# Rotary sine product and the query/key norm floor: fewer VectorE instructions, with the floor moved to GpSimd and the rotation semaphore recounted

A Trainium2 kernel in raw Bass, reviewed for correctness before it was run.

## The reference

~~~python
import numpy as np
import jax
import jax.numpy as jnp
def _softmax(x, axis=-1):
    return jax.nn.softmax(x, axis=axis)
def _gelu(x):
    return jax.nn.gelu(x, approximate=True)
def _silu(x):
    return jax.nn.silu(x)
def _sigmoid(x):
    return jax.nn.sigmoid(x)
def _layernorm(x, axis=-1, eps=1e-05):
    m = jnp.mean(x, axis=axis, keepdims=True)
    v = jnp.var(x, axis=axis, keepdims=True)
    return (x - m) / jnp.sqrt(v + eps)
def _scatter_add(tgt, idx, src, axis=0):
    return tgt.at[idx].add(src)
def _segment_sum(src, seg, n):
    return jax.ops.segment_sum(src, seg, n)
kernel_name = 'mk_macaron_d1_jaxref_r8_7745a9'
def setup_inputs(seed: int=0):
    np.random.seed(seed)
    _w = jnp.asarray
    def _L0_attn_setup():
        import jax, jax.numpy as jnp
        import numpy as np
        BASE_THETA = 0.5
        K_DOP = 0.2
        K_NOR = 0.15
        K_SERO = 0.1
        DIM = 128
        key = jax.random.key(seed)
        ks = jax.random.split(key, 9)
        scale = 1.0 / np.sqrt(DIM)
        x = jax.random.normal(ks[0], (2, 256, DIM), dtype=jnp.float32)
        Wq = jax.random.normal(ks[1], (DIM, DIM), dtype=jnp.float32) * scale
        bq = jnp.zeros((DIM,), dtype=jnp.float32)
        Wk = jax.random.normal(ks[2], (DIM, DIM), dtype=jnp.float32) * scale
        bk = jnp.zeros((DIM,), dtype=jnp.float32)
        Wv = jax.random.normal(ks[3], (DIM, DIM), dtype=jnp.float32) * scale
        bv = jnp.zeros((DIM,), dtype=jnp.float32)
        Wo = jax.random.normal(ks[4], (DIM, DIM), dtype=jnp.float32) * scale
        bo = jnp.zeros((DIM,), dtype=jnp.float32)
        return {'x': x, 'Wq': Wq, 'bq': bq, 'Wk': Wk, 'bk': bk, 'Wv': Wv, 'bv': bv, 'Wo': Wo, 'bo': bo}
    _L0_attn_in = _L0_attn_setup()
    def _L0_ffn_setup():
        import jax, jax.numpy as jnp
        import numpy as np
        DIM = 128
        DEPTH = 2
        HEADS = 8
        DIM_HEAD = 64
        WINDOW = 64
        INNER = HEADS * DIM_HEAD
        HID = int(DIM * 4 * 2 / 3)
        B, N = (2, 1024)
        QK_SCALE = 8.0
        def shift_token(t):
            t1, t2 = jnp.split(t, 2, axis=-1)
            t2 = jnp.pad(t2, ((0, 0), (1, 0), (0, 0)))[:, :-1]
            return jnp.concatenate([t1, t2], axis=-1)
        def l2norm(t):
            return t / jnp.clip(jnp.linalg.norm(t, axis=-1, keepdims=True), 1e-12)
        def rotate_half(x):
            x1, x2 = jnp.split(x, 2, axis=-1)
            return jnp.concatenate([-x2, x1], axis=-1)
        def rotary_xpos(q, k):
            n = q.shape[-2]
            half_idx = jnp.arange(0, DIM_HEAD, 2, dtype=jnp.float32)
            inv_freq = 1.0 / 10000.0 ** (half_idx / DIM_HEAD)
            t = jnp.arange(n, dtype=jnp.float32)
            freqs = t[:, None] * inv_freq[None, :]
            freqs = jnp.concatenate([freqs, freqs], axis=-1)
            base = (half_idx + 0.4 * DIM_HEAD) / (1.4 * DIM_HEAD)
            power = (t - n // 2) / float(WINDOW // 2)
            scale = base[None, :] ** power[:, None]
            scale = jnp.concatenate([scale, scale], axis=-1)
            cos, sin = (jnp.cos(freqs), jnp.sin(freqs))
            q = q * cos * scale + rotate_half(q) * sin * scale
            k = k * cos / scale + rotate_half(k) * sin / scale
            return (q, k)
        def local_attention(q, k, v):
            b, h, n, d = q.shape
            w = n // WINDOW
            bq = q.reshape(b, h, w, WINDOW, d) * QK_SCALE
            bk = k.reshape(b, h, w, WINDOW, d)
            bv = v.reshape(b, h, w, WINDOW, d)
            def look_around(t):
                p = jnp.pad(t, ((0, 0), (0, 0), (1, 0), (0, 0), (0, 0)))
                return jnp.concatenate([p[:, :, :w], p[:, :, 1:]], axis=3)
            bk, bv = (look_around(bk), look_around(bv))
            bt = jnp.arange(n).reshape(w, WINDOW)
            btp = jnp.pad(bt, ((1, 0), (0, 0)), constant_values=-1)
            btk = jnp.concatenate([btp[:w], btp[1:]], axis=1)
            sim = jnp.einsum('bhwid,bhwjd->bhwij', bq, bk)
            i = bt[:, :, None]
            j = btk[:, None, :]
            mask = (i < j) | (i > j + WINDOW) | (j == -1)
            sim = jnp.where(mask, -jnp.finfo(sim.dtype).max, sim)
            attn = jax.nn.softmax(sim, axis=-1)
            out = jnp.einsum('bhwij,bhwjd->bhwid', attn, bv)
            return out.reshape(b, h, n, d)
        def _layer(x, wqkv, qs, ksc, wo, lg, lb, w1, b1, w2, b2):
            b, n, _ = x.shape
            h = shift_token(x)
            qkv = h @ wqkv
            q, k, v = jnp.split(qkv, 3, axis=-1)
            to_heads = lambda t: t.reshape(b, n, HEADS, DIM_HEAD).transpose(0, 2, 1, 3)
            q, k, v = (to_heads(q), to_heads(k), to_heads(v))
            q = l2norm(q) * qs
            k = l2norm(k) * ksc
            q, k = rotary_xpos(q, k)
            o = local_attention(q, k, v)
            o = o.transpose(0, 2, 1, 3).reshape(b, n, INNER)
            x = x + o @ wo
            h = shift_token(x)
            mu = h.mean(-1, keepdims=True)
            var = h.var(-1, keepdims=True)
            h = (h - mu) / jnp.sqrt(var + 1e-05) * lg + lb
            h = h @ w1 + b1
            a, g = jnp.split(h, 2, axis=-1)
            h = a * jax.nn.gelu(g, approximate=False)
            x = x + h @ w2 + b2
            return x
        key = jax.random.key(seed)
        ks = jax.random.split(key, 6)
        return {'x': jax.random.normal(ks[0], (B, N, DIM), jnp.float32), 'wqkv': jax.random.normal(ks[1], (DEPTH, DIM, 3 * INNER), jnp.float32) * 0.02, 'q_scale': jnp.ones((DEPTH, DIM_HEAD), jnp.float32), 'k_scale': jnp.ones((DEPTH, DIM_HEAD), jnp.float32), 'wo': jax.random.normal(ks[2], (DEPTH, INNER, DIM), jnp.float32) * 0.02, 'ln_g': jnp.ones((DEPTH, DIM), jnp.float32), 'ln_b': jnp.zeros((DEPTH, DIM), jnp.float32), 'w1': jax.random.normal(ks[3], (DEPTH, DIM, 2 * HID), jnp.float32) * 0.02, 'b1': jnp.zeros((DEPTH, 2 * HID), jnp.float32), 'w2': jax.random.normal(ks[4], (DEPTH, HID, DIM), jnp.float32) * 0.02, 'b2': jnp.zeros((DEPTH, DIM), jnp.float32)}
    _L0_ffn_in = _L0_ffn_setup()
    _d = {'L0_attn_x': _L0_attn_in['x'], 'L0_attn_Wq': _L0_attn_in['Wq'], 'L0_attn_bq': _L0_attn_in['bq'], 'L0_attn_Wk': _L0_attn_in['Wk'], 'L0_attn_bk': _L0_attn_in['bk'], 'L0_attn_Wv': _L0_attn_in['Wv'], 'L0_attn_bv': _L0_attn_in['bv'], 'L0_attn_Wo': _L0_attn_in['Wo'], 'L0_attn_bo': _L0_attn_in['bo'], 'L0_ffn_wqkv': _L0_ffn_in['wqkv'], 'L0_ffn_q_scale': _L0_ffn_in['q_scale'], 'L0_ffn_k_scale': _L0_ffn_in['k_scale'], 'L0_ffn_wo': _L0_ffn_in['wo'], 'L0_ffn_ln_g': _L0_ffn_in['ln_g'], 'L0_ffn_ln_b': _L0_ffn_in['ln_b'], 'L0_ffn_w1': _L0_ffn_in['w1'], 'L0_ffn_b1': _L0_ffn_in['b1'], 'L0_ffn_w2': _L0_ffn_in['w2'], 'L0_ffn_b2': _L0_ffn_in['b2']}
    _x0 = _d['L0_attn_x']
    _d['L0_attn_x'] = jax.random.normal(jax.random.fold_in(jax.random.key(seed), 1), (8, 1024, 128), dtype=_x0.dtype)
    del _x0
    return _d
def reference(L0_attn_x, L0_attn_Wq, L0_attn_bq, L0_attn_Wk, L0_attn_bk, L0_attn_Wv, L0_attn_bv, L0_attn_Wo, L0_attn_bo, L0_ffn_wqkv, L0_ffn_q_scale, L0_ffn_k_scale, L0_ffn_wo, L0_ffn_ln_g, L0_ffn_ln_b, L0_ffn_w1, L0_ffn_b1, L0_ffn_w2, L0_ffn_b2):
    def _L0_attn_ref(x, Wq, bq, Wk, bk, Wv, bv, Wo, bo):
        import jax, jax.numpy as jnp
        import numpy as np
        BASE_THETA = 0.5
        K_DOP = 0.2
        K_NOR = 0.15
        K_SERO = 0.1
        DIM = 128
        q = jnp.einsum('bsd,ed->bse', x, Wq) + bq
        k = jnp.einsum('bsd,ed->bse', x, Wk) + bk
        v = jnp.einsum('bsd,ed->bse', x, Wv) + bv
        qk = jnp.einsum('bsd,btd->bst', q, k)
        theta = BASE_THETA + K_DOP * jax.nn.sigmoid(qk) + K_NOR * jnp.tanh(qk) + K_SERO * jax.nn.relu(qk)
        attn = jax.nn.softmax(theta, axis=-1)
        out = jnp.einsum('bst,btd->bsd', attn, v)
        return jnp.einsum('bsd,ed->bse', out, Wo) + bo
    def _L0_ffn_ref(x, wqkv, q_scale, k_scale, wo, ln_g, ln_b, w1, b1, w2, b2):
        import jax, jax.numpy as jnp
        import numpy as np
        DIM = 128
        DEPTH = 2
        HEADS = 8
        DIM_HEAD = 64
        WINDOW = 64
        INNER = HEADS * DIM_HEAD
        HID = int(DIM * 4 * 2 / 3)
        B, N = (2, 1024)
        QK_SCALE = 8.0
        def shift_token(t):
            t1, t2 = jnp.split(t, 2, axis=-1)
            t2 = jnp.pad(t2, ((0, 0), (1, 0), (0, 0)))[:, :-1]
            return jnp.concatenate([t1, t2], axis=-1)
        def l2norm(t):
            return t / jnp.clip(jnp.linalg.norm(t, axis=-1, keepdims=True), 1e-12)
        def rotate_half(x):
            x1, x2 = jnp.split(x, 2, axis=-1)
            return jnp.concatenate([-x2, x1], axis=-1)
        def rotary_xpos(q, k):
            n = q.shape[-2]
            half_idx = jnp.arange(0, DIM_HEAD, 2, dtype=jnp.float32)
            inv_freq = 1.0 / 10000.0 ** (half_idx / DIM_HEAD)
            t = jnp.arange(n, dtype=jnp.float32)
            freqs = t[:, None] * inv_freq[None, :]
            freqs = jnp.concatenate([freqs, freqs], axis=-1)
            base = (half_idx + 0.4 * DIM_HEAD) / (1.4 * DIM_HEAD)
            power = (t - n // 2) / float(WINDOW // 2)
            scale = base[None, :] ** power[:, None]
            scale = jnp.concatenate([scale, scale], axis=-1)
            cos, sin = (jnp.cos(freqs), jnp.sin(freqs))
            q = q * cos * scale + rotate_half(q) * sin * scale
            k = k * cos / scale + rotate_half(k) * sin / scale
            return (q, k)
        def local_attention(q, k, v):
            b, h, n, d = q.shape
            w = n // WINDOW
            bq = q.reshape(b, h, w, WINDOW, d) * QK_SCALE
            bk = k.reshape(b, h, w, WINDOW, d)
            bv = v.reshape(b, h, w, WINDOW, d)
            def look_around(t):
                p = jnp.pad(t, ((0, 0), (0, 0), (1, 0), (0, 0), (0, 0)))
                return jnp.concatenate([p[:, :, :w], p[:, :, 1:]], axis=3)
            bk, bv = (look_around(bk), look_around(bv))
            bt = jnp.arange(n).reshape(w, WINDOW)
            btp = jnp.pad(bt, ((1, 0), (0, 0)), constant_values=-1)
            btk = jnp.concatenate([btp[:w], btp[1:]], axis=1)
            sim = jnp.einsum('bhwid,bhwjd->bhwij', bq, bk)
            i = bt[:, :, None]
            j = btk[:, None, :]
            mask = (i < j) | (i > j + WINDOW) | (j == -1)
            sim = jnp.where(mask, -jnp.finfo(sim.dtype).max, sim)
            attn = jax.nn.softmax(sim, axis=-1)
            out = jnp.einsum('bhwij,bhwjd->bhwid', attn, bv)
            return out.reshape(b, h, n, d)
        def _layer(x, wqkv, qs, ksc, wo, lg, lb, w1, b1, w2, b2):
            b, n, _ = x.shape
            h = shift_token(x)
            qkv = h @ wqkv
            q, k, v = jnp.split(qkv, 3, axis=-1)
            to_heads = lambda t: t.reshape(b, n, HEADS, DIM_HEAD).transpose(0, 2, 1, 3)
            q, k, v = (to_heads(q), to_heads(k), to_heads(v))
            q = l2norm(q) * qs
            k = l2norm(k) * ksc
            q, k = rotary_xpos(q, k)
            o = local_attention(q, k, v)
            o = o.transpose(0, 2, 1, 3).reshape(b, n, INNER)
            x = x + o @ wo
            h = shift_token(x)
            mu = h.mean(-1, keepdims=True)
            var = h.var(-1, keepdims=True)
            h = (h - mu) / jnp.sqrt(var + 1e-05) * lg + lb
            h = h @ w1 + b1
            a, g = jnp.split(h, 2, axis=-1)
            h = a * jax.nn.gelu(g, approximate=False)
            x = x + h @ w2 + b2
            return x
        for l in range(DEPTH):
            x = _layer(x, wqkv[l], q_scale[l], k_scale[l], wo[l], ln_g[l], ln_b[l], w1[l], b1[l], w2[l], b2[l])
        return x
    x = L0_attn_x
    x = x + 0.5 * _L0_ffn_ref(_layernorm(x, axis=-1), L0_ffn_wqkv, L0_ffn_q_scale, L0_ffn_k_scale, L0_ffn_wo, L0_ffn_ln_g, L0_ffn_ln_b, L0_ffn_w1, L0_ffn_b1, L0_ffn_w2, L0_ffn_b2)
    x = x + _L0_attn_ref(_layernorm(x, axis=-1), L0_attn_Wq, L0_attn_bq, L0_attn_Wk, L0_attn_bk, L0_attn_Wv, L0_attn_bv, L0_attn_Wo, L0_attn_bo)
    x = x + 0.5 * _L0_ffn_ref(_layernorm(x, axis=-1), L0_ffn_wqkv, L0_ffn_q_scale, L0_ffn_k_scale, L0_ffn_wo, L0_ffn_ln_g, L0_ffn_ln_b, L0_ffn_w1, L0_ffn_b1, L0_ffn_w2, L0_ffn_b2)
    return x
_drawn_inputs = setup_inputs
def setup_inputs(seed=0):
    import zlib
    import numpy as np
    out = dict(_drawn_inputs(seed))
    spreads = {'L0_attn_bq': (0.0, 2.0),
     'L0_attn_bk': (0.0, 2.0),
     'L0_attn_bv': (0.0, 0.339),
     'L0_attn_bo': (0.0, 0.33),
     'L0_ffn_q_scale': (1.0, 0.6),
     'L0_ffn_k_scale': (1.0, 0.6),
     'L0_ffn_ln_g': (1.0, 0.6),
     'L0_ffn_ln_b': (0.0, 0.8),
     'L0_ffn_b1': (0.0, 0.8),
     'L0_ffn_b2': (0.0, 0.1)}
    factors = {'L0_ffn_wqkv': 3.281,
     'L0_ffn_wo': 3.283,
     'L0_ffn_w1': 5.334,
     'L0_ffn_w2': 5.244,
     'L0_attn_Wq': 2.806}
    for name, (base, spread) in spreads.items():
        noise = np.random.default_rng([zlib.crc32(name.encode()), seed]).standard_normal(out[name].shape)
        drawn = base * np.exp(spread * noise) if base else spread * noise
        out[name] = jnp.asarray(drawn.astype(out[name].dtype))
    for name, factor in factors.items():
        out[name] = (out[name] * factor).astype(out[name].dtype)
    return out
~~~

## The kernel before

This version passed the check below.

Parts that the change does not touch are left out, as marked.

~~~python
from contextlib import ExitStack
import numpy as np
import concourse.bass as bass
from concourse import mybir
F32 = mybir.dt.float32
BF16 = mybir.dt.bfloat16
ACT = mybir.ActivationFunctionType
ALU = mybir.AluOpType
AX_X = mybir.AxisListType.X
P = 128
HEADS, DH, WIN = 8, 64, 64
INNER = HEADS * DH
HALF = P // 2
DEPTH = 2
LAYERS = 2 * DEPTH
HID = int(P * 4 * 2 / 3)
HID_CHUNKS = [(c, min(P, HID - c)) for c in range(0, HID, P)]
GROUP = 4
GCOLS = GROUP * P
QK_SCALE = 8.0
MASKED = -1e30
HD1 = DH + 1
BANK = 512
KT = WIN + P
VU = P + 3
# ... lines 26 to 39 left out
def window_masks():
# ... lines 41 to 44 left out
    return np.stack([np.tile(np.where(m, 0.0, MASKED), (1, 4)) for m in (first, open_)]).astype(np.float32)
# ... lines 46 to 59 left out
def macaron(nc, x_in, wq_in, bq_in, wk_in, bk_in, wv_in, bv_in, wo_att_in, bo_in,
            wqkv_in, qs_in, ks_in, wo_in, lng_in, lnb_in, w1_in, b1_in, w2_in, b2_in,
            rot_in, mask_in, id_in, out):
    B, N, D = x_in.shape
    MT = N // P
    NT = B * MT
    NG = NT // GROUP
    NP = NG // 2
    NC = len(HID_CHUNKS)
# ... lines 69 to 71 left out
    with ExitStack() as ctx:
        sb = lambda n, s, dt=F32: ctx.enter_context(nc.sbuf_tensor(n, s, dt))
        sem = lambda n: ctx.enter_context(nc.semaphore(n))
        X = sb("X", [P, NT, D])
        Y = sb("Y", [P, NT, D])
# ... lines 77 to 79 left out
        psum = ctx.enter_context(nc.psum_tensor("psum", [P, 8 * BANK], F32))
# ... lines 81 to 90 left out
        lnb = sb("lnb", [P, 1])
        qks = sb("qks", [P, 2, DH])
        rot = sb("rot", [P, 4, MT, DH])
        cos = sb("cos", [P, MT, 2, DH])
        sin = sb("sin", [P, MT, 2, DH])
        mask = sb("mask", [P, 2, BANK], BF16)
        windows16 = sb("windows16", [P, P], BF16)
        hT = sb("hT", [P, MT * P + 1])
        sq = sb("sq", [P, 2 * INNER])
        ssq = sb("ssq", [P, 16])
        ssq_floor = sb("ssq_floor", [P, 16])
        rnorm = sb("rnorm", [P, 16])
        qk_cos = sb("qk_cos", [P, 2, 2 * INNER])
# ... lines 104 to 106 left out
        kT = sb("kT", [P, 4, 4, KT])
        v = sb("v", [P, 4, HEADS, HD1])
        vprev = sb("vprev", [P, 4, HEADS, HD1])
        neg_max = sb("neg_max", [P, HEADS])
        rsum = sb("rsum", [P, HEADS])
        stats = sb("stats", [P, MT, 6])
        half_even, half_diff, half_diff_sq, spread, spread_eps = (
# ... lines 114 to 154 left out
        (ident_in, consts_in, consts_done, wa_in, w1_in_sem, w2_in_sem, scales_in, b1_psum, tables_ready,
         w1g_ready, b1_ready, staged_T, hT_ready, qk_psum, v_psum, sq_ready, v_ready, ssq_ready, floor_ready,
         rnorm_ready, rot_ready, sum_ready, qkr_ready, qkT_psum, qT_ready, kT_ready,
         scores_ready, max_ready, probs_ready, probsT_psum, probsT_ready,
         pv_ready, rsum_ready, o_ready, oT_psum, oT_ready, attn_ready, x1_ready,
# ... lines 160 to 162 left out
         w1_in_sem w2_in_sem scales_in b1_psum tables_ready w1g_ready b1_ready staged_T hT_ready qk_psum v_psum
         sq_ready v_ready ssq_ready floor_ready rnorm_ready rot_ready sum_ready qkr_ready
         qkT_psum qT_ready kT_ready scores_ready max_ready probs_ready probsT_psum probsT_ready
         pv_ready rsum_ready o_ready oT_psum oT_ready attn_ready x1_ready stats_ready
# ... lines 167 to 176 left out
        h_in = [sem(f"h_in{i}") for i in range(3)]
        heads = lambda t: t.rearrange("p (h d) -> p h d", d=DH)
        def tile_at(L, row):
            return Tile(L, row, L * NT + row, row % MT) if 0 <= row < NT else None
        def group_at(L, row):
            return Group(L, row, L * NG + row, L * NP + row // 2, row % 2) if 0 <= row < NG else None
        def query_at(k):
            return Query(k, k // MT, k % MT, k // MT % 2) if 0 <= k < NT else None
        def over(L):
            return L % DEPTH < DEPTH - 1
# ... lines 187 to 199 left out
        PIECES = [[("x", 0)], [("x", 1)], [("p", 0)], [("p", 1)], [("o", 0)], [("o", 1)], [("o", 2)], []]
        FIRST = {NG - 6: [("w", 0)], NG - 5: [("w", 1)], NG - 4: [("x", 0), ("x", 1)], NG - 3: [("p", 0), ("p", 1)],
                 NG - 2: [("o", 0), ("o", 1)], NG - 1: [("o", 2)]}
        VALUES = [range(0, 3), range(3, 6), range(6, MT)]
# ... lines 204 to 211 left out
        def pair(L, g, c):
# ... lines 213 to 215 left out
            if g == 0:
                return ((0, 1), (4, 6), (0, 1))[c], None
            return ((2, 3), (4, 5), (0, 1))[c], 3
        def x_bank(t):
# ... lines 220 to 224 left out
        def norm_units(L, s):
            lo = 2 * (s + 4) + 6
            if L % DEPTH:
                return None
            if s < 0:
                return range(lo, lo + 2)
            return range(s + 14, s + 15) if 0 <= s and s + 14 < NT else None
        block = ctx.enter_context(nc.Block())
        @block.sync
        def _(sp):
# ... lines 235 to 311 left out
                    local_slot(DEPTH, early_tile(k))
            load_rows(0)
            sp.dma_start(ident[:], id_in).then_inc(ident_in, 16)
            sp.dma_start(rot[:], rot_in.rearrange("t (m p) d -> p t m d", p=P)).then_inc(consts_in, 16)
            load_scales(0)
            load_projections(0)
            load_rows(1)
            sp.dma_start(mask32, mask_in.rearrange("t p c -> p t c")).then_inc(consts_in, 16)
            load_gates(0)
            for b in range(2, B):
                load_rows(b)
            sp.wait_ge(consts_done, 3)
            program(local_slot, mlp_slot, global_slot)
            store(B - 1)
            sp.wait_ge(stored, 16 * B)
        @block.gpsimd
        def _(pool):
            def root(t):
                wait(pool, floor_ready, before(t, 0))
                wait(pool, qkr_ready, before(t, 1))
                nc.gpsimd.tensor_tensor(rnorm[:], ssq_floor[:], neg_half[:], ALU.pow).then_inc(rnorm_ready, 1)
            def total(t):
                wait(pool, rot_ready, before(t, 0, 6))
                both = qk_cos[:, t.m % 2, :]
                nc.gpsimd.tensor_tensor(both, both, qk_sin[:, t.m % 2, :], ALU.add).then_inc(sum_ready, 1)
            def deviation(L, p):
                pairs = L * NP + p
                wait(pool, eps_ready, pairs + 1)
                wait(pool, z_ready, 2 * GROUP * (pairs - 1))
                nc.gpsimd.tensor_tensor(rstd[:, pairs % 2, :], var_eps[:, pairs % 2, :], neg_half[:, 0:MT],
                                        ALU.pow).then_inc(rstd_ready, 1)
            def normalise(T, rows):
                n, q = len(rows), T % 8
                pool.wait_ge(ln_var, T + n)
                nc.gpsimd.tensor_scalar(ln_rstd[:, q:q + n], ln_moments[:, q:q + n, 1], 1e-5, None,
                                        ALU.add).then_inc(ln_eps, 1)
                units.append(T)
                pool.wait_ge(ln_eps, len(units))
                nc.gpsimd.tensor_tensor(ln_rstd[:, q:q + n], ln_rstd[:, q:q + n], neg_half[:, 0:n],
                                        ALU.pow).then_inc(ln_root, 1)
                pool.wait_ge(ln_root, len(units))
                for i, row in enumerate(rows):
                    nc.gpsimd.tensor_scalar(Y[:, row, :], X[:, row, :], ln_moments[:, q + i, 0:1],
                                            ln_rstd[:, q + i:q + i + 1], ALU.subtract, ALU.mult).then_inc(ln_ready, 1)
            units = []
            def local_slot(L, s):
# ... lines 358 to 375 left out
            def global_slot(k):
# ... lines 377 to 381 left out
                if early_tile(k) >= -4:
                    local_slot(DEPTH, early_tile(k))
            pool.wait_ge(consts_done, 2)
            for lo in (0, 2, 4):
                normalise(lo, range(lo, lo + 2))
            program(local_slot, mlp_slot, global_slot)
        @block.scalar
        def _(act):
# ... lines 390 to 398 left out
            def squares(t, i):
                act.wait_ge(qk_psum, 2 * t.n + i + 1)
                wait(act, ssq_ready, before(t, 1))
                nc.scalar.activation(sq[:, i * INNER:(i + 1) * INNER], bank(i), ACT.Square).then_inc(sq_ready, 1)
            def tokens(t):
# ... lines 404 to 413 left out
            def values(t):
                wait(act, v_psum, before(t, 0))
                wait(act, pv_ready, before(t, 4))
                if u := tile_at(t.L, t.row - 3):
                    act.wait_ge(vprev_ready[u.m % 4], 32 * (u.n // 4 + 1))
                nc.scalar.copy(v[:, t.m % 4, :, 0:DH], heads(bank(v_bank(t)))).then_inc(v_ready, 1)
            def weights(t, i):
                cols = slice(i * BANK, (i + 1) * BANK)
# ... lines 422 to 477 left out
            def mlp_slot(L, g):
                t = group_at(L, g)
                new = tile_at(L + 1, g - NG + 4) if fills(L, g) else None
                gated(t, 0)
                if new:
# ... lines 483 to 549 left out
        def _(dve):
            def tables(L):
                dve.wait_ge(scales_in, 32 * (L + 1))
                for t in range(2):
                    nc.vector.tensor_tensor(cos[:, :, t, :], rot[:, t], qks[:, t:t + 1, :].to_broadcast([P, MT, DH]),
                                            ALU.mult).then_inc(tables_ready, 1)
                for e in range(2):
                    for t in range(2):
                        lo, other = e * (DH // 2), (1 - e) * (DH // 2)
                        ins = nc.vector.tensor_tensor(
                            sin[:, :, t, lo:lo + DH // 2], rot[:, 2 + t, :, lo:lo + DH // 2],
                            qks[:, t:t + 1, other:other + DH // 2].to_broadcast([P, MT, DH // 2]), ALU.mult)
                        if e == 1:
                            ins.then_inc(tables_ready, 1)
            def gate_weights(L):
                dve.wait_ge(w1_in_sem, 16 * 9 * (L + 1))
                wait(dve, ag_psum, 3 * NG * L)
                nc.vector.tensor_scalar(w1g[:], w1[:], lng[:, 0:1], None, ALU.mult).then_inc(w1g_ready, 1)
            def gate_biases(L):
                dve.wait_ge(b1_psum, L + 1)
                wait(dve, gate_ready, 3 * NG * L)
                pb = bank(7, 0, 6).rearrange("p (h c) -> p h c", h=2)
                nc.vector.tensor_tensor(b1g[:, :, 0:2], b1[:, :, 0:2], pb[:, :, 0:2], ALU.add).then_inc(b1_ready, 1)
                last = HID_CHUNKS[-1][1]
                nc.vector.tensor_tensor(b1g[0:last, :, 2:3], b1[0:last, :, 2:3], pb[0:last, :, 2:3],
                                        ALU.add).then_inc(b1_ready, 1)
            def sin_part(t, i):
                x, y = (a.rearrange("p (h e d) -> p h e d", h=HEADS, e=2)
                        for a in (bank(i), qk_sin[:, t.m % 2, i * INNER:(i + 1) * INNER]))
                for e in range(2):
                    lo = e * (DH // 2)
                    nc.vector.tensor_tensor(
                        y[:, :, e, :], x[:, :, 1 - e, :],
                        sin[:, t.m, i:i + 1, lo:lo + DH // 2].to_broadcast([P, HEADS, DH // 2]),
                        ALU.mult).then_inc(rot_ready, 1)
            def cos_part(t, i):
                nc.vector.tensor_tensor(heads(qk_cos[:, t.m % 2, i * INNER:(i + 1) * INNER]), heads(bank(i)),
                                        cos[:, t.m, i:i + 1, :].to_broadcast([P, HEADS, DH]),
                                        ALU.mult).then_inc(rot_ready, 1)
            def maxima(t):
                for i in range(2):
                    s = bank(3 + i).rearrange("p (h k) -> p h k", k=P)
                    wait(dve, scores_ready, before(t, 0))
                    wait(dve, probs_ready, before(t, 1, 2))
                    nc.vector.tensor_reduce(neg_max[:, 4 * i:4 * i + 4], s, AX_X, ALU.max,
                                            negate=True).then_inc(max_ready, 1)
            def sums(t):
                wait(dve, pv_ready, before(t, 0))
                wait(dve, o_ready, before(t, 1, 2))
                for i, bk in enumerate((7, 2)):
                    pv = bank(bk, 0, 4 * HD1).rearrange("p (h d) -> p h d", d=HD1)
                    nc.vector.reciprocal(rsum[:, 4 * i:4 * i + 4], pv[:, :, DH]).then_inc(rsum_ready, 1)
            def shares(t):
                dve.wait_ge(rsum_ready, 2 * t.n + 2)
                wait(dve, oT_psum, before(t, 1))
                for i, bk in enumerate((7, 2)):
                    pv = bank(bk, 0, 4 * HD1).rearrange("p (h d) -> p h d", d=HD1)
                    nc.vector.tensor_tensor(
                        heads(o)[:, 4 * i:4 * i + 4, :], pv[:, :, 0:DH],
                        rsum[:, 4 * i:4 * i + 4].unsqueeze(2).to_broadcast([P, 4, DH]),
                        ALU.mult).then_inc(o_ready, 1)
            def norms(t):
                wait(dve, rnorm_ready, before(t, 0))
                wait(dve, sum_ready, before(t, 0))
                wait(dve, qkT_psum, before(t, 1, 2))
                nc.vector.tensor_tensor(heads(qkr[:]), heads(qk_cos[:, t.m % 2, :]),
                                        rnorm[:].unsqueeze(2).to_broadcast([P, 16, DH]),
                                        ALU.mult).then_inc(qkr_ready, 1)
            def queries(t):
                dve.wait_ge(sq_ready, 2 * t.n + 1)
                wait(dve, sum_ready, before(t, 2))
                wait(dve, qkr_ready, before(t, 2))
                if t.row == 0:
                    dve.wait_ge(tables_ready, 4 * t.L + 4)
                    if t.L == DEPTH:
                        dve.wait_ge(g_scores, NT)
                sin_part(t, 0)
                cos_part(t, 0)
            def keys(t):
                dve.wait_ge(sq_ready, 2 * t.n + 2)
                cos_part(t, 1)
                wait(dve, floor_ready, before(t, 1))
                nc.vector.tensor_reduce(ssq[:], sq[:].rearrange("p (h d) -> p h d", d=DH), AX_X,
                                        ALU.add).then_inc(ssq_ready, 1)
                sin_part(t, 1)
                wait(dve, ssq_ready, before(t, 0))
                wait(dve, rnorm_ready, before(t, 1))
                nc.vector.tensor_scalar_max(ssq_floor[:], ssq[:], 1e-24).then_inc(floor_ready, 1)
            def add_heads(t):
                wait(dve, attn_ready, before(t, 0))
                nc.vector.tensor_tensor(Y[:, t.row, :], bank(3, 0, P), Y[:, t.row, :], ALU.add).then_inc(x1_ready, 1)
            def statistics(L, p):
                pairs = L * NP + p
                hp, q = h[:, pairs % 3], pairs % 2
                dve.wait_ge(h_in[pairs % 3], 48 * (pairs // 3 + 1))
                for m in range(MT):
                    nc.vector.bn_stats(stats[:, m, :], hp[:, m, :]).then_inc(stats_ready, 1)
                dve.wait_ge(stats_ready, MT * (pairs + 1))
                me, se, mo, so = (stats[:, :, i] for i in (1, 2, 4, 5))
                nc.vector.tensor_scalar(half_even[:], me, 0.5, None, ALU.mult).then_inc(var_ready, 1)
                nc.vector.tensor_tensor(spread[:], se, so, ALU.add).then_inc(var_ready, 1)
                dve.wait_ge(var_ready, 6 * pairs + 2)
                nc.vector.scalar_tensor_tensor(out=mean[:, q], in0=mo, scalar=0.5, in1=half_even[:],
                                               op0=ALU.mult, op1=ALU.add).then_inc(var_ready, 1)
                nc.vector.scalar_tensor_tensor(out=half_diff[:], in0=mo, scalar=-0.5, in1=half_even[:],
                                               op0=ALU.mult, op1=ALU.add).then_inc(var_ready, 1)
                nc.vector.tensor_scalar(spread_eps[:], spread[:], 1.0 / P, 1e-5, ALU.mult, ALU.add).then_inc(var_ready, 1)
                dve.wait_ge(var_ready, 6 * pairs + 5)
                nc.vector.tensor_tensor(half_diff_sq[:], half_diff[:], half_diff[:], ALU.mult).then_inc(var_ready, 1)
                dve.wait_ge(var_ready, 6 * pairs + 6)
                wait(dve, rstd_ready, pairs - 1)
                nc.vector.tensor_tensor(var_eps[:, q], half_diff_sq[:], spread_eps[:], ALU.add).then_inc(eps_ready, 1)
            def centre(t):
                dve.wait_ge(rstd_ready, t.pairs + 1)
                wait(dve, zT_psum, t.n - 1)
                for k in range(GROUP):
                    m = t.i * GROUP + k
                    nc.vector.tensor_scalar(z[:, t.i, k, :], h[:, t.pairs % 3, m, :], mean[:, t.pairs % 2, m:m + 1],
                                            rstd[:, t.pairs % 2, m:m + 1], ALU.subtract, ALU.mult).then_inc(z_ready, 1)
            def product(t, c):
                size = HID_CHUNKS[c][1]
                dve.wait_ge(gate_ready, 3 * t.n + c + 1)
                wait(dve, mlp_ready, t.n - 1)
                nc.vector.scalar_tensor_tensor(
                    out=hid[c][0:size, t.i, :], in0=bank(pair(t.L, t.row, c)[0][0], rows=slice(0, size)),
                    scalar=b1g[0:size, 0, c:c + 1], in1=gate[c][0:size, :],
                    op0=ALU.add, op1=ALU.mult).then_inc(hid_ready, 1)
            def moments(T, rows):
                for i, row in enumerate(rows):
# ... lines 679 to 684 left out
            def half_done(t):
                done = t.L // DEPTH * NG + t.row
                dve.wait_ge(y_ready, t.n + 1)
                xs, ys = (a[:, t.row * GROUP:(t.row + 1) * GROUP, :].rearrange("p m d -> p (m d)") for a in (X, Y))
                nc.vector.scalar_tensor_tensor(out=xs, in0=ys, scalar=0.5, in1=xs, op0=ALU.mult,
                                               op1=ALU.add).then_inc(half_ready, 1)
                if t.L < LAYERS - 1:
# ... lines 692 to 744 left out
            def mlp_slot(L, g):
                t = group_at(L, g)
                new = tile_at(L + 1, g - NG + 4) if fills(L, g) else None
                if u := group_at(L, g + 1):
                    centre(u)
# ... lines 750 to 766 left out
            def prepare(n, kind, i):
                par = n % 2
                if kind == "w" and i == 0:
                    dve.wait_ge(w_in, 16 * 8)
                    dve.wait_ge(pv_ready, NT * DEPTH)
                    dve.wait_ge(scores_ready, NT * DEPTH)
                    nc.vector.tensor_copy(bqv[:, 0, :], bias[:, 0:1].to_broadcast([P, P])).then_inc(wt_ready, 1)
                    nc.vector.tensor_copy(bqv[:, 1, :], bias[:, 2:3].to_broadcast([P, P])).then_inc(wt_ready, 1)
                    nc.vector.memset(vo[:, :, :, P:P + 1], 1.0).then_inc(ones_done, 1)
                    dve.wait_ge(wt_psum, 1)
                    nc.vector.tensor_copy(wt.rearrange("p i d -> p (i d)"), bank(0, 0, 3 * P)).then_inc(wt_ready, 1)
                elif kind == "w":
# ... lines 779 to 782 left out
                    for i, factor in enumerate((1.0, 0.5, -1.0)):
                        nc.vector.tensor_scalar(wvou[:, P + i:P + i + 1], bank(1, 2 * P + 1, 2 * P + 2), factor, None,
                                                ALU.mult).then_inc(fold_ready, 1)
                        nc.vector.tensor_scalar(uoff[:, i:i + 1], bank(1, 2 * P + 2, 2 * P + 3), factor, None,
                                                ALU.mult).then_inc(fold_ready, 1)
                    nc.vector.tensor_copy(bo_all[:], bank(1, 3 * P, 4 * P)).then_inc(fold_ready, 1)
                    dve.wait_ge(fold_ready, 10)
                elif kind == "p":
# ... lines 791 to 793 left out
                    nc.vector.tensor_scalar(g_qT[:, par, i * BANK:(i + 1) * BANK], bank(piece_bank(n)),
                                            qoff[:, 0:1], None, ALU.add).then_inc(proj_ready, 1)
                elif kind == "o":
                    ms = VALUES[i]
                    dve.wait_ge(vo_psum, 3 * n + i + 1)
                    wait(dve, th_full_ready, MT * (n - 1))
                    nc.vector.tensor_tensor(shift[:, par, ms.start:ms.stop, :],
                                            bank(piece_bank(n), 0, len(ms) * VU)
                                            .rearrange("p (m d) -> p m d", d=VU)[:, :, P:VU],
                                            uoff[:].unsqueeze(1).to_broadcast([P, len(ms), 3]),
                                            ALU.add).then_inc(shift_ready, 1)
            def global_slot(k):
                if k <= 0:
                    residual(group_at(DEPTH - 1, NG - 1 + k))
                if t := query_at(k - 3):
# ... lines 809 to 813 left out
                    nc.vector.scalar_tensor_tensor(out=g_out[:, q, :], in0=acc[:, 0:P], scalar=g_rsum[:, q:q + 1],
                                                   in1=bo_all[:], op0=ALU.mult, op1=ALU.add).then_inc(g_o, 1)
                if t := query_at(k):
                    q = t.m % 2
                    wait(dve, th_full_ready, t.k + 1)
                    nc.vector.scalar_tensor_tensor(out=th_full[:, q, :], in0=th_full[:, q, :], scalar=1.5,
                                                   in1=th_half[:, q, :], op0=ALU.mult, op1=ALU.add).then_inc(mix_ready, 1)
                if u := query_at(k - 3):
                    wait(dve, g_o, u.k + 1)
# ... lines 823 to 825 left out
                if t := query_at(k):
# ... lines 827 to 829 left out
                    nc.vector.scalar_tensor_tensor(out=theta[:, q, :], in0=bank(2 * q, 0, 2 * BANK),
                                                   scalar=shift[:, t.par, t.m, 2:3], in1=th_full[:, q, :],
                                                   op0=ALU.max, op1=ALU.add).then_inc(theta_ready, 1)
                    wait(dve, theta_ready, t.k + 1)
                    nc.vector.tensor_reduce(top[:, q:q + 1], theta[:, q, :], AX_X, ALU.max).then_inc(top_ready, 1)
                    wait(dve, top_ready, t.k + 1)
                    nc.vector.tensor_scalar(bias_top[:, q:q + 1], top[:, q:q + 1], -0.1, None,
                                            ALU.mult).then_inc(bias_ready, 1)
                for n, kind, i in next_pieces(k):
                    prepare(n, kind, i)
# ... lines 840 to 847 left out
            for lo in (0, 2, 4):
                moments(lo, range(lo, lo + 2))
            nc.vector.memset(v[:, :, :, DH:HD1], 1.0).then_inc(consts_done, 1)
            nc.vector.memset(hT[HALF:P, 0:1], 0.0).then_inc(consts_done, 1)
            nc.vector.memset(h[0:1, :, 0, HALF:P], 0.0).then_inc(consts_done, 1)
# ... lines 853 to 864 left out
        def _(pe):
            def gate_offsets(L):
                pe.wait_ge(w1_in_sem, 16 * 9 * (L + 1))
                wait(pe, zT_ready, NG * L)
                if L == DEPTH:
                    pe.wait_ge(vo_ready, 3 * B)
                for half in range(2):
                    for c, (lo, size) in enumerate(HID_CHUNKS):
                        col = half * 3 + c
                        last = nc.tensor.matmul(bank(7, col, col + 1, slice(0, size)),
                                                w1[:, half * HID + lo:half * HID + lo + size], lnb[:, 0:1],
                                                start=True, stop=True)
                last.then_inc(b1_psum, 1)
            def gates(t, c):
                banks, lag = pair(t.L, t.row, c)
                lo, size = HID_CHUNKS[c]
                if c == 0:
                    pe.wait_ge(zT_ready, t.n + 1)
                if t.row == 0 and c == 0:
                    pe.wait_ge(w1g_ready, t.L + 1)
                    pe.wait_ge(rot_ready, 6 * NT * (t.L + 1))
                elif t.row == 0 and c == 1:
                    pe.wait_ge(probs_ready, 2 * NT * (t.L + 1))
                    pe.wait_ge(probsT_ready, 2 * NT * (t.L + 1) - 1)
                elif t.row == 0:
                    pe.wait_ge(hid_ready, 3 * t.n + 1)
                else:
                    pe.wait_ge(hid_ready, 3 * t.n + c + 1 - lag)
                if t.row == 1 and c == 0:
                    pe.wait_ge(x1_ready, NT * (t.L + 1))
                for half in range(2):
                    last = nc.tensor.matmul(bank(banks[half], rows=slice(0, size)),
                                            w1g[:, half * HID + lo:half * HID + lo + size], zT,
                                            start=True, stop=True)
                last.then_inc(ag_psum, 1)
            def normal_transpose(t):
                pe.wait_ge(z_ready, GROUP * (t.n + 1))
                if t.row == 0:
                    pe.wait_ge(kT_ready, 2 * NT * (t.L + 1))
# ... lines 904 to 923 left out
            def scores(t):
# ... lines 925 to 942 left out
                for hh in range(4):
                    for i in range(2):
                        rows = slice(DH * i, DH * i + DH)
                        q = qT[rows, t.m % 2, hh, :]
                        k = kT[rows, t.m % 4, hh, :]
                        nc.tensor.matmul(bank(3 + i, hh * P + lo, (hh + 1) * P, slice(0, WIN)), q[:, 0:WIN],
                                         k[:, lo:P], start=False, stop=True, skip_group_check=True)
                        last = nc.tensor.matmul(bank(3 + i, hh * P, (hh + 1) * P, slice(WIN, P)), q[:, WIN:P],
                                                k[:, WIN:KT], start=False, stop=True, skip_group_check=True)
                last.then_inc(scores_ready, 1)
            def tokens_transpose(t):
                if t.L % DEPTH == 0:
                    pe.wait_ge(ln_ready, 2 * NT * (t.L // DEPTH) + t.row + 1)
                else:
                    pe.wait_ge(y_ready, (t.L - 1) * NG + t.row // GROUP + 1)
                if x_bank(t) == 6:
                    wait(pe, hT_ready, before(t, 1, 2))
                elif x_bank(t) == 4:
                    wait(pe, probs_ready, 2 * (t.n - 4))
                elif u := tile_at(t.L, t.row - 3):
                    wait(pe, qT_ready, before(u, 0))
                elif t.row:
                    wait(pe, rot_ready, before(t, 1, 6))
                elif t.L == DEPTH:
                    pe.wait_ge(theta_ready, NT - 1)
                else:
                    wait(pe, hid_ready, 3 * (t.L * NG - 4))
                nc.tensor.transpose(bank(x_bank(t), 0, P), Y[:, t.row, :], ident[:]).then_inc(staged_T, 1)
            def heads_transpose(t):
                wait(pe, o_ready, before(t, 0, 2))
                if u := tile_at(t.L, t.row + 3):
                    wait(pe, qT_ready, before(u, 0))
                else:
                    wait(pe, oT_ready, before(t, 1))
                for c in range(INNER // P):
                    last = nc.tensor.transpose(bank(5, c * P, (c + 1) * P), o[:, c * P:(c + 1) * P], ident[:])
                last.then_inc(oT_psum, 1)
            def weigh_values(t):
                pe.wait_ge(vprev_ready[t.m % 4], 32 * (t.n // 4 + 1))
                wait(pe, o_ready, before(t, 1, 2))
                pe.wait_ge(probsT_ready, 2 * t.n + 2)
                for h in range(HEADS):
                    at_h = (h % 2) * BANK + (h // 2) * P
                    col = (h % 4) * HD1
                    bk = (7, 2)[h // 4]
                    nc.tensor.matmul(bank(bk, col, col + HD1, slice(WIN, P)),
                                     probsT[:, at_h + WIN:at_h + P], v[:, t.m % 4, h, :],
                                     start=True, stop=True)
                    last = nc.tensor.matmul(bank(bk, col, col + HD1, slice(0, WIN)),
                                            probsT[:, at_h:at_h + WIN], vprev[:, t.m % 4, h, :],
                                            start=True, stop=True)
                last.then_inc(pv_ready, 1)
            def project_qk(t, i):
                if t.row == 0 and i == 0:
                    pe.wait_ge(wa_in, 32 * (t.L + 1))
                wait(pe, hT_ready, before(t, 0, 2))
                if i == 1:
                    wait(pe, rot_ready, before(t, 1, 6))
                elif u := tile_at(t.L, t.row - 3):
                    wait(pe, kT_ready, before(u, 0, 2))
                elif t.row == 2 and t.L:
                    wait(pe, v_ready, t.n - 1)
                elif t.row == 0 and t.L == DEPTH:
                    pe.wait_ge(theta_ready, NT - 1)
                else:
                    wait(pe, rot_ready, before(t, 1, 6))
                nc.tensor.matmul(bank(i), hT[:, t.m * P:(t.m + 1) * P], wqkv[:, i * INNER:(i + 1) * INNER],
                                 start=True, stop=True).then_inc(qk_psum, 1)
            def project_v(t):
                if v_bank(t) == 0:
                    wait(pe, rot_ready, 6 * (t.n + 1) + 3)
                elif u := tile_at(t.L, t.row - 5):
                    wait(pe, oT_ready, before(u, 0))
                else:
                    wait(pe, v_ready, before(t, 1))
                    if u := tile_at(t.L, t.row - 2):
                        wait(pe, qT_ready, before(u, 0))
                nc.tensor.matmul(bank(v_bank(t)), hT[:, t.m * P:(t.m + 1) * P], wqkv[:, 2 * INNER:3 * INNER],
                                 start=True, stop=True).then_inc(v_psum, 1)
            def project_out(t):
                wait(pe, oT_ready, before(t, 0))
                if u := tile_at(t.L, t.row + 2):
                    pe.wait_ge(probs_ready, 2 * u.n + 1)
                else:
                    wait(pe, x1_ready, before(t, 1))
                for c in range(INNER // P):
                    last = nc.tensor.matmul(bank(3, 0, P), oT[:, c * P:(c + 1) * P], wo[:, c, :],
                                            start=(c == 0), stop=(c == INNER // P - 1))
                last.then_inc(attn_ready, 1)
# ... lines 1032 to 1034 left out
                if t.row == 0:
                    if i == 0 and t.L == DEPTH:
                        pe.wait_ge(g_o, NT)
                    elif i == 0 and t.L:
                        wait(pe, y_ready, NG * t.L)
                    elif i == 0:
                        pe.wait_ge(hT_ready, before(tile_at(t.L, 4), 0, 2))
                    else:
                        pe.wait_ge(b1_ready, 2 * t.L + 2)
                elif i == 1:
                    wait(pe, o_ready, before(t, 1, 2))
                for c in range(4 * i, 4 * i + 4):
                    last = nc.tensor.transpose(bank(6 + i, (c % 4) * P, (c % 4 + 1) * P),
                                               probs[:, c * P:(c + 1) * P], ident[:])
                last.then_inc(probsT_psum, 1)
            def keys_transpose(t):
                wait(pe, qkr_ready, before(t, 0))
                if u := tile_at(t.L, t.row + 2):
                    pe.wait_ge(rot_ready, 6 * u.n + 3)
                else:
                    wait(pe, kT_ready, before(t, 1, 2))
                if t.row < 2 and t.L:
                    pe.wait_ge(v_ready, t.n + 2)
                for c in range(4):
                    last = nc.tensor.transpose(bank(0, c * P, (c + 1) * P),
                                               qkr[:, INNER + c * P:INNER + (c + 1) * P], ident[:])
                last.then_inc(qkT_psum, 1)
            def queries_transpose(t):
                if t.row < 2 and t.L:
                    pe.wait_ge(rot_ready, 6 * (t.n + 3))
                elif u := tile_at(t.L, t.row + 1):
                    wait(pe, v_ready, before(u, 0))
                else:
                    wait(pe, oT_ready, before(t, 4))
                for c in range(4):
                    last = nc.tensor.transpose(bank(qT_bank(t), c * P, (c + 1) * P),
                                               qkr[:, c * P:(c + 1) * P], ident[:])
                last.then_inc(qkT_psum, 1)
            def local_slot(L, s):
                tile = lambda d: tile_at(L, s + d)
                if s < 0:
                    if t := tile(4):
                        tokens_transpose(t)
                        project_qk(t, 0)
                        project_qk(t, 1)
                    if t := tile(3):
                        project_v(t)
                    if t := tile(2):
# ... lines 1083 to 1134 left out
            def mlp_slot(L, g):
                t = group_at(L, g)
                new = tile_at(L + 1, g - NG + 4) if fills(L, g) else None
                pieces = first_pieces(L, g)
                gates(t, 0)
# ... lines 1140 to 1248 left out
_INS = ['L0_attn_x', 'L0_attn_Wq', 'L0_attn_bq', 'L0_attn_Wk', 'L0_attn_bk', 'L0_attn_Wv', 'L0_attn_bv',
        'L0_attn_Wo', 'L0_attn_bo', 'L0_ffn_wqkv', 'L0_ffn_q_scale', 'L0_ffn_k_scale', 'L0_ffn_wo',
        'L0_ffn_ln_g', 'L0_ffn_ln_b', 'L0_ffn_w1', 'L0_ffn_b1', 'L0_ffn_w2', 'L0_ffn_b2']
_TRANSPOSED = ('L0_attn_Wq', 'L0_attn_Wk', 'L0_attn_Wv', 'L0_attn_Wo')
def kernel(**inputs):
# ... lines 1254 to 1257 left out
    def declare(name, a):
        arrays[name] = a
        args.append(nc.dram_tensor(name, a.shape, mybir.dt.from_np(a.dtype), kind="ExternalInput").ap())
# ... lines 1261 to 1267 left out
    args.append(nc.dram_tensor("out_0", shape, F32, kind="ExternalOutput").ap())
# ... lines 1269 to 1272 left out
~~~

## The change

The change takes work off VectorE in the local-attention layers. The two half-head sine products of the rotary embedding become one `tensor_tensor` that reads its PSUM operand with the halves swapped by a reversed slice, so a tile adds 4 to `rot_ready` instead of 6 and every wait is scaled to match. The clamp of the squared norms at 1e-24 moves from `keys` on VectorE to `root` on GpSimd. There it runs just ahead of the power that consumes it, before the wait for the previous tile's norms.

~~~diff
--- before.py
+++ after.py
@@ -326,13 +326,15 @@
             sp.wait_ge(stored, 16 * B)
         @block.gpsimd
         def _(pool):
             def root(t):
-                wait(pool, floor_ready, before(t, 0))
+                wait(pool, ssq_ready, before(t, 0))
+                nc.gpsimd.tensor_scalar(ssq_floor[:], ssq[:], 1e-24, None, ALU.max).then_inc(floor_ready, 1)
+                pool.wait_ge(floor_ready, t.n + 1)
                 wait(pool, qkr_ready, before(t, 1))
                 nc.gpsimd.tensor_tensor(rnorm[:], ssq_floor[:], neg_half[:], ALU.pow).then_inc(rnorm_ready, 1)
             def total(t):
-                wait(pool, rot_ready, before(t, 0, 6))
+                wait(pool, rot_ready, before(t, 0, 4))
                 both = qk_cos[:, t.m % 2, :]
                 nc.gpsimd.tensor_tensor(both, both, qk_sin[:, t.m % 2, :], ALU.add).then_inc(sum_ready, 1)
             def deviation(L, p):
                 pairs = L * NP + p
@@ -575,14 +577,12 @@
                                         ALU.add).then_inc(b1_ready, 1)
             def sin_part(t, i):
                 x, y = (a.rearrange("p (h e d) -> p h e d", h=HEADS, e=2)
                         for a in (bank(i), qk_sin[:, t.m % 2, i * INNER:(i + 1) * INNER]))
-                for e in range(2):
-                    lo = e * (DH // 2)
-                    nc.vector.tensor_tensor(
-                        y[:, :, e, :], x[:, :, 1 - e, :],
-                        sin[:, t.m, i:i + 1, lo:lo + DH // 2].to_broadcast([P, HEADS, DH // 2]),
-                        ALU.mult).then_inc(rot_ready, 1)
+                part = sin[:, t.m, i, :].rearrange("p (e d) -> p e d", e=2)
+                nc.vector.tensor_tensor(y, x[:, :, ::-1, :],
+                                        part.unsqueeze(1).to_broadcast([P, HEADS, 2, DH // 2]),
+                                        ALU.mult).then_inc(rot_ready, 1)
             def cos_part(t, i):
                 nc.vector.tensor_tensor(heads(qk_cos[:, t.m % 2, i * INNER:(i + 1) * INNER]), heads(bank(i)),
                                         cos[:, t.m, i:i + 1, :].to_broadcast([P, HEADS, DH]),
                                         ALU.mult).then_inc(rot_ready, 1)
@@ -631,11 +631,8 @@
                 wait(dve, floor_ready, before(t, 1))
                 nc.vector.tensor_reduce(ssq[:], sq[:].rearrange("p (h d) -> p h d", d=DH), AX_X,
                                         ALU.add).then_inc(ssq_ready, 1)
                 sin_part(t, 1)
-                wait(dve, ssq_ready, before(t, 0))
-                wait(dve, rnorm_ready, before(t, 1))
-                nc.vector.tensor_scalar_max(ssq_floor[:], ssq[:], 1e-24).then_inc(floor_ready, 1)
             def add_heads(t):
                 wait(dve, attn_ready, before(t, 0))
                 nc.vector.tensor_tensor(Y[:, t.row, :], bank(3, 0, P), Y[:, t.row, :], ALU.add).then_inc(x1_ready, 1)
             def statistics(L, p):
@@ -881,9 +878,9 @@
                 if c == 0:
                     pe.wait_ge(zT_ready, t.n + 1)
                 if t.row == 0 and c == 0:
                     pe.wait_ge(w1g_ready, t.L + 1)
-                    pe.wait_ge(rot_ready, 6 * NT * (t.L + 1))
+                    pe.wait_ge(rot_ready, 4 * NT * (t.L + 1))
                 elif t.row == 0 and c == 1:
                     pe.wait_ge(probs_ready, 2 * NT * (t.L + 1))
                     pe.wait_ge(probsT_ready, 2 * NT * (t.L + 1) - 1)
                 elif t.row == 0:
@@ -961,9 +958,9 @@
                     wait(pe, probs_ready, 2 * (t.n - 4))
                 elif u := tile_at(t.L, t.row - 3):
                     wait(pe, qT_ready, before(u, 0))
                 elif t.row:
-                    wait(pe, rot_ready, before(t, 1, 6))
+                    wait(pe, rot_ready, before(t, 1, 4))
                 elif t.L == DEPTH:
                     pe.wait_ge(theta_ready, NT - 1)
                 else:
                     wait(pe, hid_ready, 3 * (t.L * NG - 4))
@@ -996,22 +993,22 @@
                 if t.row == 0 and i == 0:
                     pe.wait_ge(wa_in, 32 * (t.L + 1))
                 wait(pe, hT_ready, before(t, 0, 2))
                 if i == 1:
-                    wait(pe, rot_ready, before(t, 1, 6))
+                    wait(pe, rot_ready, before(t, 1, 4))
                 elif u := tile_at(t.L, t.row - 3):
                     wait(pe, kT_ready, before(u, 0, 2))
                 elif t.row == 2 and t.L:
                     wait(pe, v_ready, t.n - 1)
                 elif t.row == 0 and t.L == DEPTH:
                     pe.wait_ge(theta_ready, NT - 1)
                 else:
-                    wait(pe, rot_ready, before(t, 1, 6))
+                    wait(pe, rot_ready, before(t, 1, 4))
                 nc.tensor.matmul(bank(i), hT[:, t.m * P:(t.m + 1) * P], wqkv[:, i * INNER:(i + 1) * INNER],
                                  start=True, stop=True).then_inc(qk_psum, 1)
             def project_v(t):
                 if v_bank(t) == 0:
-                    wait(pe, rot_ready, 6 * (t.n + 1) + 3)
+                    wait(pe, rot_ready, 4 * (t.n + 1) + 2)
                 elif u := tile_at(t.L, t.row - 5):
                     wait(pe, oT_ready, before(u, 0))
                 else:
                     wait(pe, v_ready, before(t, 1))
@@ -1049,9 +1046,9 @@
                 last.then_inc(probsT_psum, 1)
             def keys_transpose(t):
                 wait(pe, qkr_ready, before(t, 0))
                 if u := tile_at(t.L, t.row + 2):
-                    pe.wait_ge(rot_ready, 6 * u.n + 3)
+                    pe.wait_ge(rot_ready, 4 * u.n + 2)
                 else:
                     wait(pe, kT_ready, before(t, 1, 2))
                 if t.row < 2 and t.L:
                     pe.wait_ge(v_ready, t.n + 2)
@@ -1060,9 +1057,9 @@
                                                qkr[:, INNER + c * P:INNER + (c + 1) * P], ident[:])
                 last.then_inc(qkT_psum, 1)
             def queries_transpose(t):
                 if t.row < 2 and t.L:
-                    pe.wait_ge(rot_ready, 6 * (t.n + 3))
+                    pe.wait_ge(rot_ready, 4 * (t.n + 3))
                 elif u := tile_at(t.L, t.row + 1):
                     wait(pe, v_ready, before(u, 0))
                 else:
                     wait(pe, oT_ready, before(t, 4))
~~~

## The check

The check is the build for the chip, then a run in the instruction-level simulator with its race detector on. The run must end, and the outputs must be finite and agree with the reference within bounds. The ways it can end:

A. it passes
B. a data race: two accesses to the same memory (SBUF, PSUM or DRAM) that nothing orders, a PSUM bank conflict among them
C. a semaphore race: a wait that different increments can meet, or an increment or clear that is not ordered with a wait and can change what the wait sees
D. deadlock or hang: instructions wait on each other for ever, whether the build finds the cycle, the simulator stops, or the run times out
E. NaN or inf turns up in an output or on the way
F. wrong values: finite, but they differ from the reference by more than the check allows
G. a read of memory that was never written or still holds another tile's data, or an access out of bounds
H. the build refuses the kernel: no space, an operand or instruction that the hardware rules do not allow, or a check of the builder such as low-precision accumulation
I. the chip stops the program with an error

## The review, before the run

**`rot_ready` counts.** A tile now runs `sin_part(t,0)`, `cos_part(t,0)`, `cos_part(t,1)`, `sin_part(t,1)`, which is 4 increments.
- Full-tile waits become `before(t, 0, 4)`, `before(t, 1, 4)`, `4 * NT * (t.L + 1)` and `4 * (t.n + 3)`.
- Half-tile waits become `4 * (t.n + 1) + 2` and `4 * u.n + 2`, meaning both bank 0 readers of that tile are done. The old `+ 3` meant the same.
- Every visible wait is converted. A stale factor of 6 in the omitted code would hang.

**Sine product.** `y[:, :, e]` receives `x[:, :, 1-e]` times sine half `e`, as before. The operand shapes are `[P, 8, 2, 32]`, so each has three free dimensions. The Trainium skill's page on DVE scalar operands gives this instruction three 3-D patterns, so it fits. The step of -32 stays inside the bank. The remaining build risk is whether the slicer accepts `::-1`.

**`ssq`.** VectorE writes it after `wait(dve, floor_ready, before(t, 1))`, so the GpSimd read for t-1 has finished. GpSimd reads it after `ssq_ready`. Safe.

**`rnorm`.** The power still waits `qkr_ready, before(t, 1)`, so `norms(t-1)` has read it. Safe.

**`ssq_floor`, read after write.** `pool.wait_ge(floor_ready, t.n + 1)` separates the clamp from the power. Safe.

**`ssq_floor`, write after read.** This is the place that deserves the least trust. The buffer is single. The power of t-1 reads it and the clamp of t overwrites it. The old clamp had `wait(dve, rnorm_ready, before(t, 1))` for exactly this pair, and that line is gone.

The new clamp is preceded only by `wait(pool, ssq_ready, before(t, 0))`. The wait that would carry the power of t-1, `qkr_ready`, comes after the clamp.

Does `ssq_ready` of t carry it indirectly?
- The reduce waits `floor_ready` up to t-1, which was raised before that power.
- `queries(t)` waits `sum_ready` and `qkr_ready` only up to t-2.
- `norms(t-1)` is where VectorE waits for `rnorm_ready` of t-1, and it comes after `keys(t)`. `norms(t-1)` waits for `queries_transpose(t-2)`, which for early rows of layers 1 to 3 waits `4 * (t.n + 3)` with its own t at t-2. That is the whole of tile t, including `sin_part(t,1)` in `keys(t)`. VectorE is in order, so any other arrangement would deadlock.
- The self-waits inside `normalise` might close the gap in even layers, but `norm_units` returns None for odd layers.

Take t.n = 70, in layer 1. The clamp starts at `ssq_ready >= 71`. Its history contains `floor_ready` 70, but no wait that implies `rnorm_ready` 70. Only GpSimd program order separates the two accesses.

The code treats same-engine reuse as needing a semaphore. The old `keys` waited VectorE's own `floor_ready` before rewriting `ssq`. `sums` waits its own `o_ready` before rewriting `rsum`. `queries` waits its own `qkr_ready` before rewriting `qk_cos`. If the detector wants what these lines supply, it reports a GpSimd write against a GpSimd read of `ssq_floor`. Both instructions are elementwise on the same partitions, so wrong values are unlikely. A wait on `rnorm_ready` for t-1 before the clamp would close it.

**Deadlock.** `keys(t)` now needs GpSimd to reach `root(t-1)`. The old code needed the power of t-1 slightly later in the same function. This is safe unless GpSimd runs `total(t)` before `root(t-1)`, which is improbable.

**PSUM banks 0 and 1.** Readers and release points keep their order. Safe.

**Numerics.** The clamp and the products are unchanged, and all inputs are written before use.

Chances: A 31%, B 52%, C 1%, D 4%, E 1%, F 1%, G 1%, H 8%, I 1%.

Forecast: B

## The result

The version failed with a data race.

~~~text
RaceCondition: Single-core race (core 0)
WRITE(ssq_floor) without proper synchronization with prior op READ(ssq_floor) which is Pool instruction #347, but this WRITE is only synchronized with Pool instructions through #346.
Prior Instruction I-1835 :  PL TensorTensor wait:S[qkr_ready]>=54 out=[dt.float32@rnorm_set:[[16, 128], [1, 16]]] in=[dt.float32@ssq_floor_set:[[16, 128], [1, 16]], dt.float32@neg_half_set:[[16, 128], [1, 16]]] op=AluOpType.pow  update:S[rnorm_ready]++1
Current Instruction I-1839 :  PL TensorScalarPtr wait:S[ssq_ready]>=56 out=[dt.float32@ssq_floor_set:[[16, 128], [1, 16]]] in=[dt.float32@ssq_set:[[16, 128], [1, 16]], 0.000000000000000000000001] op0=AluOpType.max reverse0=False op1=AluOpType.bypass reverse1=False apply_transpose=False is_tensor_scalar_addr=False is_scalar_tensor_tensor=False is_tensor_tensor_scan=False negate_second_output=False  update:S[floor_ready]++1
~~~

## The repair

A later version passed the same check. Against the failing version:

~~~diff
--- before.py
+++ after.py
@@ -322,18 +322,19 @@
                 load_rows(b)
             sp.wait_ge(consts_done, 3)
             program(local_slot, mlp_slot, global_slot)
             store(B - 1)
             sp.wait_ge(stored, 16 * B)
         @block.gpsimd
         def _(pool):
             def root(t):
                 wait(pool, ssq_ready, before(t, 0))
+                wait(pool, rnorm_ready, before(t, 1))
                 nc.gpsimd.tensor_scalar(ssq_floor[:], ssq[:], 1e-24, None, ALU.max).then_inc(floor_ready, 1)
                 pool.wait_ge(floor_ready, t.n + 1)
                 wait(pool, qkr_ready, before(t, 1))
                 nc.gpsimd.tensor_tensor(rnorm[:], ssq_floor[:], neg_half[:], ALU.pow).then_inc(rnorm_ready, 1)
             def total(t):
                 wait(pool, rot_ready, before(t, 0, 4))
                 both = qk_cos[:, t.m % 2, :]
                 nc.gpsimd.tensor_tensor(both, both, qk_sin[:, t.m % 2, :], ALU.add).then_inc(sum_ready, 1)
             def deviation(L, p):
~~~

## Why

**The fault.** GpSimd reads and rewrites the single buffer `ssq_floor` in `root`, and no wait in `root` orders the rewrite after the previous tile's read. The lines are:

- `wait(pool, ssq_ready, before(t, 0))`, the only wait in `root` ahead of the new clamp.
- `nc.gpsimd.tensor_scalar(ssq_floor[:], ssq[:], 1e-24, None, ALU.max)`, the write.
- `nc.gpsimd.tensor_tensor(rnorm[:], ssq_floor[:], neg_half[:], ALU.pow)`, the read.

Before the change the clamp stood in `keys` on VectorE, behind `wait(dve, rnorm_ready, before(t, 1))`. That wait held the write until the earlier power was done. The move to GpSimd dropped it.

**The numbers.** The definition of `before` is left out, but its uses fit `before(t, back)` = t.n + 1 - back. `ssq_ready` and `qkr_ready` each rise once per tile.
- The current instruction waits for `ssq_ready` at 56, so it is the clamp of t.n = 55.
- The prior one waits for `qkr_ready` at 54, so it is the power of t.n = 54.
- NT is 64, so both lie in layer 0, at rows 54 and 55.

The reduce that raises `ssq_ready` to 56 first waits for `floor_ready` at 55, and the clamp of tile 54 raised that. So the clamp of 55 inherits GpSimd's history up to the clamp of 54. In `root` the power of 54 is the next compute instruction after that clamp. This fits the message, which puts the read at #347 and the synchronisation at #346.

`wait(pool, qkr_ready, before(t, 1))` comes too late to help, because it stands after the clamp. `pool.wait_ge(floor_ready, t.n + 1)` stands after the clamp too; it is there to order the write of a tile before its own read.

**Why tile 55 and not an earlier one.** `normalise` makes GpSimd wait for later GpSimd work through `ln_eps` and `ln_root`. Such a wait would also cover an earlier power. `norm_units` hands out one row per slot only while `s + 14 < NT`, so the last unit in layer 0 is at s = 49. Tile 55 as the first bare trip fits `root` working four tiles ahead of the slot with `normalise` after it, but the order inside GpSimd's `local_slot` is left out.

**The repair.** The one added line is `wait(pool, rnorm_ready, before(t, 1))` ahead of the clamp. For t.n = 55 it asks for 55, which the power of tile 54 raises when it completes. The write is now ordered after the read on every trip, in even and odd layers alike, whether or not `normalise` runs between. This is a cure, since it supplies the missing order itself. It cannot deadlock on its own, because the awaited power stands earlier in GpSimd's code order.

**Unrelated lines.** The merged `sin_part` with its reversed slice, the recount of `rot_ready` from 6 to 4 and the rescaled wait in `total` are untouched by the repair, and the repaired version passes with them.

**Not settled.** The message reports one race. Whether rows 56 and up, or the odd layers, would have been reported as well was not run.

## On a chip

Harm is unlikely: the Trainium skill's "GPSIMD Engine Reference" page says each core serves its own 16 partitions and starts the next instruction when its share of the last one is finished, and the stale reads it reports are of partitions that a different core wrote. Here the clamp and the power work elementwise on the same partitions, so by that page each core has finished its read before its write. This rests on that page and the code; nothing was run on a chip.

## The review in hindsight

The review was right. The deciding step was to ask what the removed `wait(dve, rnorm_ready, before(t, 1))` had protected. It then followed `ssq_ready` back and found only `floor_ready` of the previous tile, raised one compute instruction before the power. The message shows the same boundary, and the repair is the wait the review named.

Two details were weaker. The review placed the gap in layer 1, writing that the waits in `normalise` "might close the gap in even layers, but `norm_units` returns None for odd layers". The same function also returns None in even layers once `s + 14 < NT` fails, from s = 50 on. The run failed in layer 0 at t.n = 55.

The example t.n = 70 also leaned on an order between `norms(t-1)` and `keys(t)` that was derived from `queries_transpose`. That wait holds only for `t.row < 2 and t.L`, and with NT = 64 the tile two before 70 is row 4 of its layer. The conclusion carried over to tile 55, but the derivation given did not cover 70 or 55.

## What to carry to other kernels

When an instruction moves to another engine, list every wait that stood before it and say which hazard each one covered: the read of fresh data and the reuse of the buffer are separate. If writer and reader of a single buffer end up on the same engine, do not count on program order to satisfy this race detector, which rejected it here on GpSimd; look for a wait ahead of the next write that carries the last reader's completion. Other work on that engine can cover the gap on some trips, so check the trips where that work has run out.
